# Rescheduling the first batch: earlier GpSimd row difference, later output-weight sums and bias adds, narrower use of the GpSimd DMA queue

A Trainium2 kernel in Tile, reviewed for correctness before it was run.

## The reference

~~~python
import numpy as np
import jax
import jax.numpy as jnp
def _softmax(x, axis=-1):
    return jax.nn.softmax(x, axis=axis)
def _gelu(x):
    return jax.nn.gelu(x, approximate=True)
def _silu(x):
    return jax.nn.silu(x)
def _sigmoid(x):
    return jax.nn.sigmoid(x)
def _layernorm(x, axis=-1, eps=1e-5):
    m = jnp.mean(x, axis=axis, keepdims=True)
    v = jnp.var(x, axis=axis, keepdims=True)
    return (x - m) / jnp.sqrt(v + eps)
def _scatter_add(tgt, idx, src, axis=0):
    return tgt.at[idx].add(src)
def _segment_sum(src, seg, n):
    return jax.ops.segment_sum(src, seg, n)
kernel_name = 'mk_adj_resnorm_d2_adj_512_a51daa'
def setup_inputs(seed: int = 0):
    np.random.seed(seed)
    _w = jnp.asarray
    def _rec_inputs():
        import jax
        import jax.numpy as jnp
        _gk = jax.random.key(seed)
        x = -0.0001117 + 0.9999 * jax.random.normal(jax.random.fold_in(_gk, 1), (32, 512, 512), jnp.float32)
        _a = jax.random.bernoulli(jax.random.fold_in(_gk, 2), 0.015625, (512, 512))
        _a = jnp.logical_or(_a, jnp.swapaxes(_a, -1, -2))
        _a = jnp.logical_or(_a, jnp.eye(512, dtype=bool))
        adj = _a.astype(jnp.int32)
        return x, adj
    x, adj = _rec_inputs()
    def _L0_gnn_setup():
        import jax, jax.numpy as jnp
        import numpy as np
        B, N, F, F1 = (1024, 75, 512, 256)
        NEG = -1000000000.0
        ALPHA = 0.2
        key = jax.random.key(seed)
        k1, k2, k3, k4 = jax.random.split(key, 4)
        X = jax.random.normal(k1, (B, N, F), dtype=jnp.float32)
        A = jax.random.randint(k2, (N, N), 0, 2, dtype=jnp.int32)
        W = jax.random.normal(k3, (F, F1), dtype=jnp.float32) * (1.0 / np.sqrt(F))
        a = jax.random.normal(k4, (2, F1, 1), dtype=jnp.float32) * (1.0 / np.sqrt(F1))
        return {'X': X, 'A': A, 'W': W, 'a': a}
    _L0_gnn_all = _L0_gnn_setup()
    _L0_gnn_in = {k: v for k, v in _L0_gnn_all.items() if k in ('W', 'a', )}
    del _L0_gnn_all
    def _L1_gnn_setup():
        import jax, jax.numpy as jnp
        import numpy as np
        D_MODEL = 512
        NUM_HEADS = 8
        D_HEAD = D_MODEL // NUM_HEADS
        B, N = (4, 2048)
        key = jax.random.key(seed)
        ks = jax.random.split(key, 10)
        s = 1.0 / np.sqrt(D_MODEL)
        inp = {'h': jax.random.normal(ks[0], (B, N, D_MODEL), dtype=jnp.float32), 'adj': jax.random.randint(ks[1], (N, N), 0, 2, dtype=jnp.int32), 'Wq': jax.random.uniform(ks[2], (D_MODEL, D_MODEL), jnp.float32, -s, s), 'bq': jax.random.uniform(ks[3], (D_MODEL,), jnp.float32, -s, s), 'Wk': jax.random.uniform(ks[4], (D_MODEL, D_MODEL), jnp.float32, -s, s), 'bk': jax.random.uniform(ks[5], (D_MODEL,), jnp.float32, -s, s), 'Wv': jax.random.uniform(ks[6], (D_MODEL, D_MODEL), jnp.float32, -s, s), 'bv': jax.random.uniform(ks[7], (D_MODEL,), jnp.float32, -s, s), 'Wo': jax.random.uniform(ks[8], (D_MODEL, D_MODEL), jnp.float32, -s, s), 'bo': jax.random.uniform(ks[9], (D_MODEL,), jnp.float32, -s, s)}
        return inp
    _L1_gnn_all = _L1_gnn_setup()
    _L1_gnn_in = {k: v for k, v in _L1_gnn_all.items() if k in ('Wq', 'bq', 'Wk', 'bk', 'Wv', 'bv', 'Wo', 'bo', )}
    del _L1_gnn_all
    return {
        "x": x,
        "adj": adj,
        "L0_gnn_W": _L0_gnn_in["W"],
        "L0_gnn_a": _L0_gnn_in["a"],
        "L1_gnn_Wq": _L1_gnn_in["Wq"],
        "L1_gnn_bq": _L1_gnn_in["bq"],
        "L1_gnn_Wk": _L1_gnn_in["Wk"],
        "L1_gnn_bk": _L1_gnn_in["bk"],
        "L1_gnn_Wv": _L1_gnn_in["Wv"],
        "L1_gnn_bv": _L1_gnn_in["bv"],
        "L1_gnn_Wo": _L1_gnn_in["Wo"],
        "L1_gnn_bo": _L1_gnn_in["bo"],
    }
def reference(x, adj, L0_gnn_W, L0_gnn_a, L1_gnn_Wq, L1_gnn_bq, L1_gnn_Wk, L1_gnn_bk, L1_gnn_Wv, L1_gnn_bv, L1_gnn_Wo, L1_gnn_bo):
    import jax
    import jax.numpy as jnp
    def _L0_gnn_ref(X, A, W, a):
        import jax, jax.numpy as jnp
        import numpy as np
        B, N, F, F1 = (1024, 75, 512, 256)
        NEG = -1000000000.0
        ALPHA = 0.2
        h = jnp.einsum('bnf,fo->bno', X, W)
        att_self = jnp.einsum('bno,od->bnd', h, a[0])
        att_neigh = jnp.einsum('bno,od->bnd', h, a[1])
        e = att_self + jnp.swapaxes(att_neigh, 1, 2)
        e = jax.nn.leaky_relu(e, ALPHA)
        adj = A.astype(h.dtype)
        e = e + NEG * (1.0 - adj)[None, :, :]
        alpha = jax.nn.softmax(e, axis=-1)
        out = jnp.einsum('bij,bjo->bio', alpha, h)
        return jnp.concatenate([out, h], axis=-1)
    def _L1_gnn_ref(h, adj, Wq, bq, Wk, bk, Wv, bv, Wo, bo):
        import jax, jax.numpy as jnp
        import numpy as np
        D_MODEL = 512
        NUM_HEADS = 8
        D_HEAD = D_MODEL // NUM_HEADS
        B, N = (4, 2048)
        b, n, _ = h.shape
        def split_heads(x):
            return x.reshape(b, n, NUM_HEADS, D_HEAD).transpose(0, 2, 1, 3)
        q = split_heads(h @ Wq.T + bq)
        k = split_heads(h @ Wk.T + bk)
        v = split_heads(h @ Wv.T + bv)
        scale = 1.0 / np.sqrt(D_HEAD)
        scores = jnp.einsum('bhqd,bhkd->bhqk', q, k) * scale
        mask = (adj == 0)[None, None, :, :]
        scores = jnp.where(mask, -jnp.inf, scores)
        attn = jax.nn.softmax(scores, axis=-1)
        out = jnp.einsum('bhqk,bhkd->bhqd', attn, v)
        out = out.transpose(0, 2, 1, 3).reshape(b, n, D_MODEL)
        return out @ Wo.T + bo
    x = _layernorm(x + _L0_gnn_ref(x, adj, L0_gnn_W, L0_gnn_a), axis=-1)
    x = _layernorm(x + _L1_gnn_ref(x, adj, L1_gnn_Wq, L1_gnn_bq, L1_gnn_Wk, L1_gnn_bk, L1_gnn_Wv, L1_gnn_bv, L1_gnn_Wo, L1_gnn_bo), axis=-1)
    return x
_drawn_inputs = setup_inputs
def setup_inputs(seed=0):
    import zlib
    import numpy as np
    out = dict(_drawn_inputs(seed))
    spreads = {}
    factors = {'L1_gnn_bq': 48.391, 'L1_gnn_bk': 64.0, 'L1_gnn_bv': 3.894}
    for name, (base, spread) in spreads.items():
        noise = np.random.default_rng([zlib.crc32(name.encode()), seed]).standard_normal(out[name].shape)
        drawn = base * np.exp(spread * noise) if base else spread * noise
        out[name] = jnp.asarray(drawn.astype(out[name].dtype))
    for name, factor in factors.items():
        out[name] = (out[name] * factor).astype(out[name].dtype)
    return out
~~~

## The kernel before

This version passed the check below.

~~~python
import math
from contextlib import ExitStack
import concourse.bass as bass
import concourse.tile as tile
from concourse import mybir
from concourse.masks import make_identity
from concourse._compat import with_exitstack
F32 = mybir.dt.float32
BF16 = mybir.dt.bfloat16
AF = mybir.ActivationFunctionType
ALU = mybir.AluOpType
P = 128
G = 32
EPS = 1e-5
ALPHA = 0.2
MASK0 = -(2.0**98)
MASKED = 5.0 * MASK0
MIN_INIT = 3e38
@with_exitstack
def kernel_body(
    ctx: ExitStack,
    tc: tile.TileContext,
    x: bass.AP,
    xt: bass.AP,
    adj: bass.AP,
    w: bass.AP,
    wt: bass.AP,
    a: bass.AP,
    wqt: bass.AP,
    wkt: bass.AP,
    wvt: bass.AP,
    wot: bass.AP,
    bq: bass.AP,
    bk: bass.AP,
    bv: bass.AP,
    bo: bass.AP,
    out: bass.AP,
):
    nc = tc.nc
    def _prelu(out, in_, bias):
        nc.scalar.activation(out, in_, AF.Identity, bias=bias)
        nc.vector.scalar_tensor_tensor(out, out, ALPHA, out, ALU.mult, ALU.max)
    B, N, F = x.shape
    F1 = w.shape[1]
    H = 8
    D = F // H
    NB = N // P
    FC = F // P
    PB = 9
    OC = F1 // P
    NP = H // 2
    SCALE = 1.0 / math.sqrt(D)
    assert math.frexp(SCALE)[0] == 0.5 and D == 64
    const = ctx.enter_context(tc.tile_pool(name="const", bufs=1))
    io = ctx.enter_context(tc.tile_pool(name="io", bufs=1))
    act = ctx.enter_context(tc.tile_pool(name="act", bufs=1))
    prob = ctx.enter_context(tc.tile_pool(name="prob", bufs=2))
    small = ctx.enter_context(tc.tile_pool(name="small", bufs=4))
    dram = ctx.enter_context(tc.tile_pool(name="dram", bufs=2, space=bass.MemoryType.DRAM))
    ps_s = ctx.enter_context(tc.tile_pool(name="ps_s", bufs=4, space=bass.MemoryType.PSUM))
    ps_m = ctx.enter_context(tc.tile_pool(name="ps_m", bufs=4, space=bass.MemoryType.PSUM))
    in_order = {
        mybir.EngineType.PE, mybir.EngineType.SP, mybir.EngineType.DVE,
        mybir.EngineType.Activation, mybir.EngineType.Pool,
    }
    ctx.enter_context(tc.manual_schedule(engines=in_order))
    ident = const.tile([P, P], F32, name="ident")
    make_identity(nc, ident)
    eps = const.tile([P, 1], F32, name="eps")
    nc.gpsimd.memset(eps, EPS)
    w_sb = const.tile([P, FC, 2 + F1], F32, name="w_sb")
    mask0t = const.tile([P, NB, N], BF16, name="mask0t")
    mask1 = const.tile([P, NB, N], BF16, name="mask1")
    wq_sb = const.tile([P, FC, F], F32, name="wq_sb")
    wk_sb = const.tile([P, FC, F], F32, name="wk_sb")
    wqx_sb = const.tile([P, 3, 2, 2, P], F32, name="wqx_sb")
    wkx_sb = const.tile([P, 3, 2, 2, P], F32, name="wkx_sb")
    wv_sb = const.tile([P, FC, F], F32, name="wv_sb")
    wvx_sb = const.tile([P, 3, 2, F // 2], F32, name="wvx_sb")
    wo_sb = const.tile([P, FC, F], F32, name="wo_sb")
    wox_sb = const.tile([P, 3, 2, F // 2], F32, name="wox_sb")
    bq_sb = const.tile([P, FC], F32, name="bq_sb")
    bqs_sb = const.tile([P, FC], F32, name="bqs_sb")
    bk_sb = const.tile([P, FC], F32, name="bk_sb")
    bv_sb = const.tile([P, FC], F32, name="bv_sb")
    bo_sb = const.tile([P, F], F32, name="bo_sb")
    st = {}
    def load_xt(b):
        if b == 1:
            xt_sb = act.tile([P, FC, N], F32, name="xt_1", tag="tx")
        else:
            xt_sb = prob.tile([P, FC, N], F32, name=f"xt_{b}", tag="et", bufs=1)
        src = xt[b].rearrange("(c p) n -> p c n", p=P)
        if b == 0:
            for i in range(NB):
                rows = slice(i * P, (i + 1) * P)
                nc.sync.dma_start(xt_sb[:, :, rows], src[:, :, rows])
        else:
            nc.sync.dma_start(xt_sb, src)
        st["xt", b] = xt_sb
    def load_x(b):
        x_sb = io.tile([P, NB, F], F32, name=f"x_{b}", tag="x", bufs=3)
        nc.sync.dma_start(x_sb, x[b].rearrange("(c p) f -> p c f", p=P))
        st["x1", b] = x_sb
    nc.sync.dma_start(w_sb[:, :, 2:], w.rearrange("(c p) o -> p c o", p=P))
    first = prob.tile([P, 8 * F], F32, name="first", tag="pt", bufs=1)
    wt_sb = first[:, : OC * F].rearrange("p (c f) -> p c f", c=OC)
    nc.sync.dma_start(wt_sb, wt.rearrange("(c p) f -> p c f", p=P))
    a_sb = const.tile([P, OC, 2], F32, name="a_sb")
    nc.sync.dma_start(a_sb, a)
    load_xt(0)
    adj_sb = prob.tile([P, NB, N], adj.dtype, name="adj_sb", tag="t", bufs=1)
    nc.sync.dma_start(adj_sb, adj.rearrange("(c p) n -> p c n", p=P))
    load_x(0)
    for dst, src in ((wq_sb, wqt), (wk_sb, wkt), (wv_sb, wvt)):
        nc.sync.dma_start(dst, src.rearrange("(c p) d -> p c d", p=P))
    load_xt(1)
    adjp_sb = act.tile([P, NB, N], adj.dtype, name="adjp_sb", tag="x1t")
    for g in range(4):
        nc.sync.dma_start(
            adjp_sb[g * G : (g + 1) * G],
            adj[g * P : (g + 1) * P].rearrange("(i q) n -> q i n", q=G),
        )
    nc.sync.dma_start(wo_sb, wot.rearrange("(c p) d -> p c d", p=P))
    load_x(1)
    nc.gpsimd.dma_start(bq_sb, bq)
    nc.gpsimd.dma_start(bk_sb, bk)
    with nc.allow_non_contiguous_dma(reason="512 numbers, once"):
        nc.gpsimd.dma_start(bv_sb, bv.rearrange("(c p) -> p c", p=P))
    nc.gpsimd.dma_start(bo_sb, bo.partition_broadcast(P))
    pa = ps_m.tile([P, FC, 2], F32, name="pa", tag="m")
    for c in range(FC):
        for o in range(OC):
            nc.tensor.matmul(
                pa[:, c, :],
                wt_sb[:, o, c * P : (c + 1) * P],
                a_sb[:, o, :],
                start=(o == 0),
                stop=(o == OC - 1),
            )
    nc.vector.tensor_copy(w_sb[:, :, :2], pa)
    def masks0():
        mask0 = prob.tile([P, NB, N], BF16, name="mask0", tag="rows", bufs=1)
        st["mask0"] = mask0
        maskf = first[:, 4 * F :].rearrange("p (c n) -> p c n", c=NB)
        for c in range(NB):
            nc.vector.tensor_scalar(
                maskf[:, c, :], adj_sb[:, c, :], -1.0, -MASK0, ALU.add, ALU.mult
            )
            nc.vector.tensor_scalar(
                mask0[:, c, :], maskf[:, c, :], MASKED / MASK0, None, ALU.mult
            )
        for j in range(NB):
            pm = ps_m.tile([P, N], F32, name=f"pm_{j}", tag="m")
            for i in range(NB):
                nc.tensor.transpose(
                    pm[:, i * P : (i + 1) * P], maskf[:, i, j * P : (j + 1) * P], ident
                )
            if j % 2 == 0:
                nc.vector.tensor_copy(mask0t[:, j, :], pm)
            else:
                nc.scalar.copy(mask0t[:, j, :], pm)
    def masks1():
        for c in range(NB):
            nc.vector.tensor_scalar(
                mask1[:, c, :].rearrange("p (g i q) -> p i g q", g=4, i=NB),
                adjp_sb[:, c, :].rearrange("p (i g q) -> p i g q", g=4, i=NB),
                0.0,
                MASKED,
                ALU.is_equal,
                ALU.mult,
            )
    def weight_sums():
        for c in range(FC):
            nc.scalar.activation(wq_sb[:, c, :], wq_sb[:, c, :], AF.Identity, scale=SCALE)
        pairs = "p c (s i d) -> p i c s d"
        for w_t, x_t, view, s in (
            (wq_sb, wqx_sb, pairs, 2),
            (wk_sb, wkx_sb, pairs, 2),
            (wv_sb, wvx_sb, "p c (s i d) -> p i c (s d)", 1),
        ):
            v = w_t.rearrange(view, s=s, i=2)
            lo, hi = slice(0, FC // 2), slice(FC // 2, FC)
            a11, a21 = v[:, 0, lo], v[:, 1, lo]
            a12, a22 = v[:, 0, hi], v[:, 1, hi]
            s1, s2, s4 = (x_t[:, i] for i in range(3))
            nc.vector.tensor_tensor(s1, a21, a22, ALU.add)
            nc.scalar.activation(a22, a22, AF.Identity, scale=-1.0)
            nc.vector.tensor_tensor(s2, s1, a11, ALU.subtract)
            yield
            nc.vector.tensor_tensor(s4, a12, s2, ALU.subtract)
            nc.vector.tensor_tensor(a21, a11, a21, ALU.subtract)
            yield
    def output_quarters():
        v = wo_sb.rearrange("p c (i d) -> p i c d", i=2)
        lo, hi = slice(0, FC // 2), slice(FC // 2, FC)
        return v[:, 0, lo], v[:, 0, hi], v[:, 1, lo], v[:, 1, hi]
    def output_sums():
        a11, a12, a21, a22 = output_quarters()
        s1, s2, s4 = (wox_sb[:, i] for i in range(3))
        nc.gpsimd.tensor_tensor(s1, a21, a22, ALU.add)
        nc.gpsimd.tensor_tensor(s2, s1, a11, ALU.subtract)
        nc.gpsimd.tensor_tensor(s4, a12, s2, ALU.subtract)
        nc.gpsimd.tensor_tensor(a21, a11, a21, ALU.subtract)
        nc.scalar.activation(a22, a22, AF.Identity, scale=-1.0)
    def output_weights():
        a11, _, a21, a22 = output_quarters()
        nc.gpsimd.tensor_tensor(a21, a11, a21, ALU.subtract)
        nc.scalar.activation(a22, a22, AF.Identity, scale=-1.0)
    def matmul_f(ps, lhs, rhs):
        for c in range(FC):
            nc.tensor.matmul(ps, lhs(c), rhs(c), start=(c == 0), stop=(c == FC - 1))
    def psum(name):
        return ps_m.tile([P, N], F32, name=name, tag="m")
    def ln_stats(z, key, i):
        if ("ln", key) not in st:
            st["ln", key] = (
                small.tile([P, NB, 2], F32, name=f"mv_{key}", tag="mv", bufs=3),
                small.tile([P, NB], F32, name=f"rstd_{key}", tag="rstd", bufs=3),
            )
        mv, _ = st["ln", key]
        stats = small.tile([P, 6], F32, name=f"stats_{key}_{i}", tag="stats")
        nc.vector.bn_stats(stats, z[:, i, :])
        nc.vector.bn_aggr(mv[:, i, :], stats)
    def ln_root(key, tiles=range(NB)):
        mv, rstd = st["ln", key]
        lo, hi = tiles[0], tiles[-1] + 1
        nc.scalar.activation(rstd[:, lo:hi], mv[:, lo:hi, 1], AF.Sqrt, bias=eps)
    def ln_inverse(key, tiles=range(NB)):
        _, rstd = st["ln", key]
        lo, hi = tiles[0], tiles[-1] + 1
        nc.vector.reciprocal(rstd[:, lo:hi], rstd[:, lo:hi])
    def ln_norm(z, key, i):
        mv, rstd = st["ln", key]
        nc.vector.tensor_scalar(
            z[:, i, :],
            z[:, i, :],
            mv[:, i, 0:1],
            rstd[:, i : i + 1],
            ALU.subtract,
            ALU.mult,
        )
    def layernorm(z, key, tiles):
        for i in tiles:
            ln_stats(z, key, i)
        ln_root(key, tiles)
        ln_inverse(key, tiles)
        for i in tiles:
            ln_norm(z, key, i)
    def minus_max(out, scores, mask, least):
        nc.vector.tensor_tensor_reduce(
            out=out,
            in0=scores,
            in1=mask,
            scale=-1.0,
            scalar=MIN_INIT,
            op0=ALU.add,
            op1=ALU.min,
            accum_out=least,
        )
    def transpose_blocks(t, i, src):
        nc.vector.transpose(
            t[:, :, :, i, :].rearrange("p r c q -> p c r q"),
            src.rearrange("p (c r k) -> p c r k", r=4, k=G),
        )
    def move_one(dst, t):
        for g in range(4):
            for r in range(4):
                nc.sync.dma_start(
                    dst[r * G : (r + 1) * G, g], t[g * G : (g + 1) * G, r]
                )
    def move_pair(dst, t, queues):
        for g in range(4):
            for r in range(4):
                queues[(4 * g + r) % len(queues)].dma_start(
                    dst[r * G : (r + 1) * G, g], t[g * G : (g + 1) * G, r]
                )
    def row_of(column, ps):
        for i in range(NB):
            nc.tensor.transpose(
                ps[:, i * P : (i + 1) * P], column(i).to_broadcast([P, P]), ident
            )
    def l0_project(b, i):
        if i == 0:
            h_sb = act.tile([P, NB, F1 + 3], F32, name=f"h_{b}", tag="h")
            nc.gpsimd.memset(h_sb[:, :, F1 + 2 :], 1.0)
            st["h", b] = h_sb
        xt_sb, h_sb = st["xt", b], st["h", b]
        ph = ps_m.tile([P, 2 + F1], F32, name=f"ph_{b}_{i}", tag="m")
        matmul_f(ph, lambda c: xt_sb[:, c, i * P : (i + 1) * P], lambda c: w_sb[:, c, :])
        nc.scalar.copy(h_sb[:, i, : F1 + 2], ph)
    def l0_add_h(b):
        h_sb, z = st["h", b], st["x1", b]
        for i in range(NB):
            nc.gpsimd.tensor_tensor(
                z[:, i, F1:], z[:, i, F1:], h_sb[:, i, 2 : F1 + 2], ALU.add
            )
    def l0_columns(b):
        h_sb = st["h", b]
        att = small.tile([P, 2, NB], F32, name=f"att_{b}", tag="att", bufs=2)
        nc.scalar.copy(att, h_sb[:, :, 0:2].rearrange("p i k -> p k i"))
        d = dram.tile([2, P, NB], F32, name=f"d_att_{b}", tag="datt")
        nc.sync.dma_start(d.rearrange("k p i -> p k i"), att)
        rows = prob.tile([P, 2, P, NB], F32, name=f"rows_{b}", tag="rows", bufs=1)
        nc.sync.dma_start(rows, d.partition_broadcast(P))
        st["rows", b] = rows
    def l0_maxima(b):
        h_sb = st["h", b]
        least = small.tile([P, NB], F32, name=f"least0_{b}", tag="least0", bufs=2)
        if b == 0:
            pn, mask = psum("pn"), st["mask0"]
            row_of(lambda i: h_sb[:, i, 1:2], pn)
        else:
            pn, mask = prob.tile([P, N], F32, name=f"pn_{b}", tag="p", bufs=PB), mask1
            nc.gpsimd.tensor_copy(
                pn.rearrange("p (g i q) -> p g i q", g=4, i=NB),
                st["rows", b][:, 1].rearrange("p (g q) i -> p g i q", g=4),
            )
        for i in range(NB):
            junk = prob.tile([P, N], F32, name=f"junk_{b}_{i}", tag="p", bufs=PB)
            minus_max(junk, pn, mask[:, i, :], least[:, i : i + 1])
        if b == 0:
            nc.vector.tensor_tensor(least, h_sb[:, :, 0], least, ALU.subtract)
            leaky(least)
        st["least", b] = least
    def leaky(t):
        nc.vector.scalar_tensor_tensor(t, t, ALPHA, t, ALU.mult, ALU.max)
    def l0_write(b):
        d = dram.tile([P, NB], F32, name=f"d_least_{b}", tag="dleast")
        nc.sync.dma_start(d, st["least", b])
        st["least", b] = d
    def l0_read(b):
        nc.sync.dma_start(
            st["rows", b][:, 1], st["least", b].partition_broadcast(P)
        )
    def l0_row(b):
        rows = st["rows", b]
        row = prob.tile([P, N], F32, name=f"row_{b}", tag="p", bufs=PB)
        nc.gpsimd.tensor_tensor(
            row.rearrange("p (i g q) -> p i g q", i=NB, g=4),
            rows[:, 0].rearrange("p (g q) i -> p i g q", g=4),
            rows[:, 1].rearrange("p (i q) g -> p i g q", i=NB),
            ALU.subtract,
        )
        st["row", b] = row
    def l0_scores(b, tiles=range(NB)):
        h_sb = st["h", b]
        if b == 0:
            pself = psum("pself")
            row_of(lambda i: h_sb[:, i, 0:1], pself)
        else:
            pself = st["rows", b][:, 0].rearrange("p q i -> p i q")
        if 0 in tiles:
            st["et", b] = prob.tile([P, NB, N], F32, name=f"et_{b}", tag="et", bufs=1)
        et = st["et", b]
        for j in tiles:
            e = et[:, j, :] if b == 0 else et[:, j, :].rearrange("p (i q) -> p i q", i=NB)
            _prelu(e, pself, h_sb[:, j, 1:2])
            engine = nc.vector if b == 0 and j >= 2 else nc.gpsimd
            engine.tensor_tensor(et[:, j, :], et[:, j, :], mask0t[:, j, :], ALU.add)
    def l0_row_first():
        most, row = st["least", 0], psum("pl")
        row_of(lambda i: most[:, i : i + 1], row)
        st["row", 0] = row
    def l0_weights(b):
        et, row = st["et", b], st["row", b]
        for j in range(NB):
            nc.vector.tensor_tensor(et[:, j, :], et[:, j, :], row, ALU.subtract)
            nc.scalar.activation(et[:, j, :], et[:, j, :], AF.Exp)
    def l0_values(b, i):
        h_sb, z = st["h", b], st["x1", b]
        et = st["et", b]
        po = ps_m.tile([P, F1 + 1], F32, name=f"po_{b}_{i}", tag="m")
        for j in range(NB):
            nc.tensor.matmul(
                po,
                et[:, j, i * P : (i + 1) * P],
                h_sb[:, j, 2:],
                start=(j == 0),
                stop=(j == NB - 1),
            )
        inv = small.tile([P, 1], F32, name=f"inv0_{b}_{i}", tag="inv0", bufs=2)
        nc.vector.reciprocal(inv, po[:, F1:])
        nc.vector.scalar_tensor_tensor(
            z[:, i, :F1], po[:, :F1], inv, z[:, i, :F1], ALU.mult, ALU.add
        )
    def x1_blocks(b):
        z = st["x1", b]
        t = act.tile([P, 4, FC, NB, G], F32, name=f"x1t_b_{b}", tag="tx", bufs=1)
        for i in range(NB):
            transpose_blocks(t, i, z[:, i, :])
        x1t = act.tile([P, 4, FC, NB * G], F32, name=f"x1t_{b}", tag="x1t")
        move_one(x1t.rearrange("p g c (i q) -> p g c i q", i=NB), t)
        st["x1t", b] = x1t
    def x1_first():
        z = st["x1", 0]
        x1t = act.tile([P, 4, FC, NB * G], F32, name="x1t_0", tag="x1t")
        for i in range(NB):
            px = psum(f"px_{i}")
            for c in range(FC):
                cols = slice(c * P, (c + 1) * P)
                nc.tensor.transpose(px[:, cols], z[:, i, cols], ident)
            nc.scalar.copy(
                x1t[:, :, :, i * G : (i + 1) * G].rearrange("p g c q -> p c g q"),
                px.rearrange("p (c g q) -> p c g q", c=FC, g=4),
            )
        st["x1t", 0] = x1t
    def x1_sums(b, engine):
        x1t = st["x1t", b]
        tx = act.tile([P, 4, 2, FC // 2, NB * G], F32, name=f"tx_{b}", tag="tx")
        b11, b12 = x1t[:, 0:2, 0:2], x1t[:, 2:4, 0:2]
        b21, b22 = x1t[:, 0:2, 2:4], x1t[:, 2:4, 2:4]
        t1, t2, t3, t4 = (tx[:, i] for i in range(4))
        engine.tensor_tensor(t1, b12, b11, ALU.subtract)
        engine.tensor_tensor(t3, b22, b12, ALU.subtract)
        engine.tensor_tensor(t2, b22, t1, ALU.subtract)
        engine.tensor_tensor(t4, t2, b21, ALU.subtract)
        st["tx", b] = tx
    def add_bias(b):
        z = st["x1", b]
        for i in range(NB):
            nc.gpsimd.tensor_tensor(z[:, i, :], z[:, i, :], bo_sb, ALU.add)
    def project_two(b, s):
        x1t, tx = st["x1t", b], st["tx", b]
        half = N // 2
        def product(ps, weights, moving, start=True):
            for k in range(2):
                for c in range(FC // 2):
                    nc.tensor.matmul(
                        ps[:, k * half : (k + 1) * half],
                        weights(k, c),
                        moving(c),
                        start=start and k == 0 and c == 0,
                        stop=c == FC // 2 - 1,
                        skip_group_check=True,
                    )
        def a_(i, f):
            cols = slice((2 * s + i) * P, (2 * s + i + 1) * P)
            return lambda k, c: (wq_sb, wk_sb)[k][:, 2 * f + c, cols]
        def s_(i):
            return lambda k, c: (wqx_sb, wkx_sb)[k][:, i, c, s, :]
        def b_(f, j):
            return lambda c: x1t[:, 2 * j : 2 * j + 2, 2 * f + c, :]
        def t_(i):
            return lambda c: tx[:, i, :, c, :]
        def copy(ps, name):
            t = prob.tile([P, N], F32, name=f"{name}_{b}_{s}", tag="p", bufs=PB)
            nc.scalar.copy(t, ps)
            return t
        out = []
        for i in range(2):
            t = act.tile([P, 2, N], F32, name=f"qk_{b}_{2 * s + i}", tag="qk", bufs=2)
            st["qk", b, 2 * s + i] = t
            out.append(t)
        def result(i, j, ps, other):
            for k, bias in enumerate((bqs_sb, bk_sb)):
                cols = slice(k * half, (k + 1) * half)
                nc.vector.scalar_tensor_tensor(
                    out[i][:, k, j * half : (j + 1) * half],
                    ps[:, cols],
                    bias[:, 2 * s + i : 2 * s + i + 1],
                    other[:, cols],
                    ALU.add,
                    ALU.add,
                )
        b1, b3, b4 = (psum(f"pw{i}_{b}_{s}") for i in (1, 3, 4))
        product(b1, a_(0, 0), b_(0, 0))
        p1 = copy(b1, "p1")
        product(b3, s_(0), t_(0))
        p5 = copy(b3, "p5")
        product(b4, a_(1, 0), t_(2))
        p7 = copy(b4, "p7")
        nc.gpsimd.tensor_tensor(p7, p7, p5, ALU.add)
        b2 = psum(f"pw2_{b}_{s}")
        product(b2, a_(0, 1), b_(1, 0))
        yield
        result(0, 0, b2, p1)
        product(b1, s_(1), t_(1), start=False)
        u2 = copy(b1, "u2")
        yield
        result(1, 1, b1, p7)
        product(b3, s_(2), b_(1, 1), start=False)
        yield
        result(0, 1, b3, u2)
        product(b4, a_(1, 1), t_(3), start=False)
        yield
        result(1, 0, b4, u2)
    def project_v(b):
        x1t, tx = st["x1t", b], st["tx", b]
        half = F // 2
        def product(ps, columns, weights, start=True):
            for k in range(2):
                for c in range(FC // 2):
                    nc.tensor.matmul(
                        ps[:, k * half : (k + 1) * half],
                        columns(k, c),
                        weights(c),
                        start=start and k == 0 and c == 0,
                        stop=c == FC // 2 - 1,
                        skip_group_check=True,
                    )
        def a_(i, f):
            cols = slice(i * half, (i + 1) * half)
            return lambda c: wv_sb[:, 2 * f + c, cols]
        def s_(i):
            return lambda c: wvx_sb[:, i, c, :]
        def b_(f, j):
            return lambda k, c: x1t[:, 2 * j + k, 2 * f + c, :]
        def t_(i):
            return lambda k, c: tx[:, i, k, c, :]
        def copy(ps, name):
            t = prob.tile([P, N], F32, name=f"{name}_{b}_v", tag="p", bufs=PB)
            nc.scalar.copy(t, ps)
            return t
        out = []
        for j in range(2):
            v = act.tile([P, 2, F], F32, name=f"v_{b}_{j}", tag="v", bufs=2)
            st["v", b, j] = v
            out.append(v)
        def result(i, j, ps, other):
            nc.vector.tensor_tensor(
                out[j][:, :, i * half : (i + 1) * half],
                ps.rearrange("p (k d) -> p k d", k=2),
                other.rearrange("p (k d) -> p k d", k=2),
                ALU.add,
            )
        b1 = psum(f"pv1_{b}")
        product(b1, b_(0, 0), a_(0, 0))
        p1 = copy(b1, "p1")
        yield
        b3, b4 = psum(f"pv3_{b}"), psum(f"pv4_{b}")
        product(b3, t_(0), s_(0))
        p5 = copy(b3, "p5")
        product(b4, t_(2), a_(1, 0))
        p7 = copy(b4, "p7")
        nc.gpsimd.tensor_tensor(p7, p7, p5, ALU.add)
        product(b1, t_(1), s_(1), start=False)
        u2 = copy(b1, "u2")
        b2 = psum(f"pv2_{b}")
        product(b2, b_(1, 0), a_(0, 1))
        product(b3, b_(1, 1), s_(2), start=False)
        product(b4, t_(3), a_(1, 1), start=False)
        yield
        result(0, 0, b2, p1)
        result(0, 1, b3, u2)
        result(1, 1, b1, p7)
        result(1, 0, b4, u2)
    def head_scores(b, hp, i):
        qk = st["qk", b, hp]
        if i == 0:
            st["t", b, hp] = prob.tile(
                [P, 4, 2, FC, NB, G], F32, name=f"t_{b}_{hp}", tag="t", bufs=1
            )
            st["tot", b, hp] = small.tile(
                [P, 2, NB], F32, name=f"tot_{b}_{hp}", tag="total", bufs=3
            )
        t, total = st["t", b, hp], st["tot", b, hp]
        pss = []
        for j in range(2):
            rows = slice(j * D, (j + 1) * D)
            ps = ps_s.tile([P, N], F32, name=f"ps_{b}_{hp}_{i}_{j}", tag="s")
            nc.tensor.matmul(
                ps, qk[rows, 0, i * P : (i + 1) * P], qk[rows, 1, :], start=True, stop=True
            )
            pss.append(ps)
        for j in range(2):
            name = f"{b}_{hp}_{i}_{j}"
            p = prob.tile([P, N], F32, name=f"p_{name}", tag="p", bufs=PB)
            least = small.tile([P, 1], F32, name=f"least_{name}", tag="least", bufs=6)
            minus_max(p, pss[j], mask1[:, i, :], least)
            nc.scalar.activation(
                p, p, AF.Exp, bias=least, scale=-1.0, accum_out=total[:, j, i : i + 1]
            )
            st.setdefault(("p", b, hp), []).append((j, i, p))
    def head_blocks(b, hp, queues=(nc.sync,)):
        t, total = st.pop(("t", b, hp)), st.pop(("tot", b, hp))
        for j, i, p in st.pop(("p", b, hp)):
            transpose_blocks(t[:, :, j], i, p)
        nc.vector.reciprocal(total, total)
        d = dram.tile([2, P, NB], F32, name=f"d_tot_{b}_{hp}", tag="dtot")
        nc.sync.dma_start(d.rearrange("j p i -> p j i"), total)
        st["inv", b, hp] = d
        pt = prob.tile([P, 4, 2, FC, NB, G], F32, name=f"pt_{b}_{hp}", tag="pt", bufs=1)
        move_pair(pt, t, queues)
        st["pt", b, hp] = pt
    def head_inverse(b, hp):
        d = st["inv", b, hp]
        inv = act.tile([P, P, NB], F32, name=f"inv_{b}_{hp}", tag="inv")
        for j in range(2):
            nc.gpsimd.dma_start(inv[j * D : (j + 1) * D], d[j].partition_broadcast(D))
        st["inv", b, hp] = inv
    def head_values(b, hp, bank=None):
        pt, inv = st.pop(("pt", b, hp)), st.pop(("inv", b, hp))
        po = (bank or psum)(f"pav_{b}_{hp}")
        for c in range(NB):
            for j in range(2):
                head = 2 * hp + j
                nc.tensor.matmul(
                    po[j * D : (j + 1) * D, :],
                    st["v", b, c // 2][:, c % 2, head * D : (head + 1) * D],
                    pt[:, :, j, c, :, :].rearrange("p g i q -> p g (i q)"),
                    start=(c == 0),
                    stop=(c == NB - 1),
                )
        if hp % 2 == 0:
            st["ot", b, hp // 2] = act.tile(
                [P, 2, N], F32, name=f"ot_{b}_{hp // 2}", tag="ot", bufs=3
            )
        ot = st["ot", b, hp // 2][:, hp % 2]
        nc.vector.tensor_tensor(
            ot.rearrange("p (g i q) -> p g i q", g=4, i=NB),
            po.rearrange("p (g i q) -> p g i q", g=4, i=NB),
            inv.rearrange("p (g q) i -> p g i q", g=4),
            ALU.mult,
        )
    def finish_seven(b):
        z = st["x1", b]
        half = F // 2
        ots = [st["ot", b, f] for f in range(2)]
        def quarter(f, j):
            return ots[f][:, :, j * 2 * P : (j + 1) * 2 * P]
        def product(ps, columns, weights, start=True):
            for k in range(2):
                for c in range(FC // 2):
                    nc.tensor.matmul(
                        ps[:, k * half : (k + 1) * half],
                        columns[:, c, k * P : (k + 1) * P],
                        weights(c),
                        start=start and k == 0 and c == 0,
                        stop=c == FC // 2 - 1,
                        skip_group_check=True,
                    )
        def a_(i, f):
            cols = slice(i * half, (i + 1) * half)
            return lambda c: wo_sb[:, 2 * f + c, cols]
        def s_(i):
            return lambda c: wox_sb[:, i, c, :]
        def copy(ps, name):
            t = prob.tile([P, N], F32, name=f"{name}_{b}_o", tag="p", bufs=PB)
            nc.scalar.copy(t, ps)
            return t
        def add(engine, i, j, term):
            to = z[:, 2 * j : 2 * j + 2, i * half : (i + 1) * half]
            engine.tensor_tensor(
                to, to, term.rearrange("p (k d) -> p k d", k=2), ALU.add
            )
        b11, b12, b21, b22 = (quarter(f, j) for f, j in ((0, 0), (0, 1), (1, 0), (1, 1)))
        b2, b3 = psum(f"pf2_{b}"), psum(f"pf3_{b}")
        product(b2, b21, a_(0, 1))
        product(b3, b22, s_(2))
        yield
        add(nc.vector, 0, 0, b2)
        add(nc.vector, 0, 1, b3)
        yield
        to = prob.tile([P, 2, N], F32, name=f"to_{b}", tag="rows", bufs=1)
        t1, t2, t3, t4 = b12, b22, to[:, :, : 2 * P], b21
        nc.gpsimd.tensor_tensor(t3, b22, b12, ALU.subtract)
        nc.gpsimd.tensor_tensor(t1, b12, b11, ALU.subtract)
        nc.gpsimd.tensor_tensor(t2, b22, t1, ALU.subtract)
        nc.gpsimd.tensor_tensor(t4, t2, b21, ALU.subtract)
        yield
        b1 = psum(f"pf1_{b}")
        product(b1, b11, a_(0, 0))
        yield
        add(nc.vector, 0, 0, b1)
        yield
        b4, b5 = psum(f"pf4_{b}"), psum(f"pf5_{b}")
        product(b1, t2, s_(1), start=False)
        u2 = copy(b1, "u2")
        product(b4, t3, a_(1, 0))
        p7 = copy(b4, "p7")
        add(nc.gpsimd, 0, 1, u2)
        add(nc.gpsimd, 1, 0, u2)
        yield
        product(b5, t1, s_(0))
        product(b4, t4, a_(1, 1), start=False)
        yield
        add(nc.vector, 1, 1, b5)
        add(nc.vector, 0, 1, b5)
        add(nc.gpsimd, 1, 1, u2)
        add(nc.gpsimd, 1, 1, p7)
        add(nc.vector, 1, 0, b4)
    def finish(b, i, chunks=range(FC)):
        if 0 in chunks:
            st["pf", b, i] = psum(f"pf_{b}_{i}")
        ps, z = st["pf", b, i], st["x1", b]
        for c in chunks:
            nc.tensor.matmul(
                ps,
                st["ot", b, c // 2][:, c % 2, i * P : (i + 1) * P],
                wo_sb[:, c, :],
                start=(c == 0),
                stop=(c == FC - 1),
            )
        if FC - 1 not in chunks:
            return
        nc.vector.tensor_tensor(z[:, i, :], ps, z[:, i, :], ALU.add)
        o = out[b].rearrange("(c p) f -> p c f", p=P)
        layernorm(z, f"1_{b}_{i}", [i])
        nc.sync.dma_start(o[:, i, :], z[:, i, :])
    def out_stats(b):
        z, key = st["x1", b], f"1_{b}"
        for i in range(NB):
            ln_stats(z, key, i)
    def out_norm(b):
        z, key = st["x1", b], f"1_{b}"
        mv, rstd = st["ln", key]
        ln_inverse(key)
        shift = small.tile([P, NB], F32, name=f"shift_{b}", tag="shift", bufs=2)
        nc.vector.scalar_tensor_tensor(
            shift, mv[:, :, 0], -1.0, rstd, ALU.mult, ALU.mult
        )
        for i in range(NB):
            nc.scalar.activation(
                z[:, i, :],
                z[:, i, :],
                AF.Identity,
                bias=shift[:, i : i + 1],
                scale=rstd[:, i : i + 1],
            )
    def store(b):
        nc.sync.dma_start(out[b].rearrange("(c p) f -> p c f", p=P), st["x1", b])
    def l0_norm(b, tiles=range(NB)):
        z, key = st["x1", b], f"0_{b}"
        ln_inverse(key, tiles)
        for i in tiles:
            ln_norm(z, key, i)
    def steps(todo):
        for _ in todo:
            pass
    for i in range(NB):
        l0_project(0, i)
    masks0()
    l0_maxima(0)
    l0_scores(0)
    l0_add_h(0)
    l0_row_first()
    l0_weights(0)
    nc.vector.tensor_scalar(bqs_sb, bq_sb, SCALE, None, ALU.mult)
    sums = weight_sums()
    next(sums)
    next(sums)
    for i in range(NB):
        l0_values(0, i)
        ln_stats(st["x1", 0], "0_0", i)
        ln_root("0_0", [i])
        if i > 0:
            l0_norm(0, [i - 1])
    l0_norm(0, [NB - 1])
    next(sums)
    next(sums)
    masks1()
    l0_project(1, 0)
    l0_project(1, 1)
    x1_first()
    l0_project(1, 2)
    l0_project(1, 3)
    l0_columns(1)
    x1_sums(0, nc.vector)
    steps(sums)
    steps(project_two(0, 0))
    l0_maxima(1)
    l0_write(1)
    l0_read(1)
    def l0_output(b):
        for i in range(NB):
            l0_values(b, i)
            ln_stats(st["x1", b], f"0_{b}", i)
        ln_root(f"0_{b}")
    def output_bias():
        pb = psum("pb")
        matmul_f(
            pb, lambda c: bv_sb[:, c : c + 1].to_broadcast([P, P]), lambda c: wo_sb[:, c, :]
        )
        nc.vector.tensor_tensor(bo_sb, pb, bo_sb, ALU.add)
    before = None
    for b in range(B):
        more = b < B - 1
        seven = finish_seven(b - 1) if b > 0 else None
        for hp in range(NP):
            head_scores(b, hp, 0)
            head_scores(b, hp, 1)
            if hp == 0:
                values = project_v(b)
                next(values)
                if more:
                    l0_scores(b + 1, [0, 1])
            elif hp == 1:
                if b == 0:
                    l0_output(1)
                else:
                    if more:
                        l0_weights(b + 1)
                    next(seven)
            elif hp == 2:
                if b > 0:
                    next(seven)
                if b > 0 and more:
                    add_bias(b + 1)
            else:
                if b > 0:
                    if not more:
                        steps(seven)
                        output_weights()
                    out_stats(b - 1)
                if b + 2 < B:
                    for i in range(NB):
                        l0_project(b + 2, i)
                    l0_columns(b + 2)
                if b > 0:
                    ln_root(f"1_{b - 1}")
            head_scores(b, hp, 2)
            head_scores(b, hp, 3)
            if b > 0 and hp in (1, 2):
                next(seven)
            if b > 0 and hp == 3:
                out_norm(b - 1)
            queues = [nc.sync]
            if b == 0 or not more:
                queues.append(nc.gpsimd)
            if not more and hp == 3:
                queues.append(nc.scalar)
            head_blocks(b, hp, queues)
            if before is not None:
                head_values(*before)
            if hp == 0:
                if more:
                    l0_row(b + 1)
                    leaky(st["row", b + 1])
                next(values)
                head_inverse(b, 0)
                if more:
                    l0_add_h(b + 1)
                    l0_scores(b + 1, [2, 3])
                steps(values)
                if b == 0:
                    l0_weights(1)
            elif hp == 1:
                head_inverse(b, 1)
                if b > 0:
                    next(seven)
                if b > 0 and more:
                    l0_output(b + 1)
                if b + 2 < B:
                    load_xt(b + 2)
                two = project_two(b, 1)
                if more:
                    l0_norm(b + 1)
                steps(two)
                if more:
                    x1_blocks(b + 1)
            elif hp == 2:
                if b == 0:
                    output_bias()
                    output_sums()
                    add_bias(0)
                    add_bias(1)
                else:
                    next(seven)
                    if more:
                        steps(seven)
                head_inverse(b, 2)
                if more:
                    x1_sums(b + 1, nc.gpsimd)
            else:
                if b + 2 < B:
                    l0_maxima(b + 2)
                    l0_write(b + 2)
                if b > 0:
                    store(b - 1)
                if b + 2 < B:
                    l0_read(b + 2)
                    load_x(b + 2)
                if more:
                    steps(project_two(b + 1, 0))
                head_inverse(b, 3)
            before = (b, hp)
    b = B - 1
    for i in range(NB):
        finish(b, i, range(FC - 1))
    head_values(b, 3, lambda name: ps_s.tile([P, N], F32, name=name, tag="s"))
    for i in range(NB):
        finish(b, i, [FC - 1])
def kernel(
    x,
    adj,
    L0_gnn_W,
    L0_gnn_a,
    L1_gnn_Wq,
    L1_gnn_bq,
    L1_gnn_Wk,
    L1_gnn_bk,
    L1_gnn_Wv,
    L1_gnn_bv,
    L1_gnn_Wo,
    L1_gnn_bo,
):
    import numpy as np
    import concourse.bacc as bacc
    from concourse.bass_utils import run_bass_kernel_spmd
    x, adj, W, a, Wq, bq, Wk, bk, Wv, bv, Wo, bo = (
        np.asarray(v)
        for v in (
            x, adj, L0_gnn_W, L0_gnn_a, L1_gnn_Wq, L1_gnn_bq, L1_gnn_Wk, L1_gnn_bk,
            L1_gnn_Wv, L1_gnn_bv, L1_gnn_Wo, L1_gnn_bo,
        )
    )
    laid_out = {
        "x": x,
        "xt": x.transpose(0, 2, 1),
        "adj": adj,
        "w": W,
        "wt": W.T,
        "a": a.reshape(2, -1, P).transpose(2, 1, 0),
        "wqt": Wq.T,
        "wkt": Wk.T,
        "wvt": Wv.T,
        "wot": Wo.T,
        "bq": bq.reshape(-1, P).T,
        "bk": bk.reshape(-1, P).T,
        "bv": bv,
        "bo": bo,
    }
    nc = bacc.Bacc("TRN2", target_bir_lowering=False, num_devices=1)
    arrays, args = {}, []
    for name, v in laid_out.items():
        v = np.ascontiguousarray(v)
        arrays[f"in_{name}_dram"] = v
        args.append(
            nc.dram_tensor(
                f"in_{name}_dram", v.shape, mybir.dt.from_np(v.dtype), kind="ExternalInput"
            ).ap()
        )
    args.append(nc.dram_tensor("out_0_dram", x.shape, F32, kind="ExternalOutput").ap())
    with tile.TileContext(nc) as tc:
        kernel_body(tc, *args)
    r = run_bass_kernel_spmd(nc, [arrays], core_ids=[0])
    return r.results[0]["out_0_dram"]
~~~

## The change

The change rebalances GpSimd work around the first batch of the pipelined loop. The row difference for batch 1 is issued earlier, before that batch's first score tiles. The sums over the output weights and the bias adds for batches 0 and 1 move from the third head pair to the fourth, closer to where they are needed. The probability moves use the GpSimd DMA queue only in the later head pairs of the first and last batches, so in the earlier head pairs their descriptor work no longer sits in front of GpSimd arithmetic.

~~~diff
--- before.py
+++ after.py
@@ -782,8 +782,10 @@
             head_scores(b, hp, 1)
             if hp == 0:
                 values = project_v(b)
                 next(values)
+                if b == 0:
+                    l0_row(1)
                 if more:
                     l0_scores(b + 1, [0, 1])
             elif hp == 1:
                 if b == 0:
@@ -802,8 +804,11 @@
                     if not more:
                         steps(seven)
                         output_weights()
                     out_stats(b - 1)
+                else:
+                    output_sums()
+                    add_bias(0)
                 if b + 2 < B:
                     for i in range(NB):
                         l0_project(b + 2, i)
                     l0_columns(b + 2)
@@ -815,18 +820,19 @@
                 next(seven)
             if b > 0 and hp == 3:
                 out_norm(b - 1)
             queues = [nc.sync]
-            if b == 0 or not more:
+            if hp == 2 and b == 0 or hp >= 2 and not more:
                 queues.append(nc.gpsimd)
             if not more and hp == 3:
                 queues.append(nc.scalar)
             head_blocks(b, hp, queues)
             if before is not None:
                 head_values(*before)
             if hp == 0:
+                if b > 0 and more:
+                    l0_row(b + 1)
                 if more:
-                    l0_row(b + 1)
                     leaky(st["row", b + 1])
                 next(values)
                 head_inverse(b, 0)
                 if more:
@@ -851,11 +857,8 @@
                     x1_blocks(b + 1)
             elif hp == 2:
                 if b == 0:
                     output_bias()
-                    output_sums()
-                    add_bias(0)
-                    add_bias(1)
                 else:
                     next(seven)
                     if more:
                         steps(seven)
@@ -873,8 +876,10 @@
                     load_x(b + 2)
                 if more:
                     steps(project_two(b + 1, 0))
                 head_inverse(b, 3)
+                if b == 0:
+                    add_bias(1)
             before = (b, hp)
     b = B - 1
     for i in range(NB):
         finish(b, i, range(FC - 1))
~~~

## The check

The check is the build for the chip, then a run in the instruction-level simulator with its race detector on. The run must end, and the outputs must be finite and agree with the reference within bounds. The ways it can end:

A. it passes
B. a data race: two accesses to the same memory (SBUF, PSUM or DRAM) that nothing orders, a PSUM bank conflict among them
C. a semaphore race: a wait that different increments can meet, or an increment or clear that is not ordered with a wait and can change what the wait sees
D. deadlock or hang: instructions wait on each other for ever, whether the build finds the cycle, the simulator stops, or the run times out
E. NaN or inf turns up in an output or on the way
F. wrong values: finite, but they differ from the reference by more than the check allows
G. a read of memory that was never written or still holds another tile's data, or an access out of bounds
H. the build refuses the kernel: no space, an operand or instruction that the hardware rules do not allow, or a check of the builder such as low-precision accumulation
I. the chip stops the program with an error

## The review, before the run

All five engines are named in `manual_schedule(engines=in_order)`. Each engine therefore keeps program order, and Tile adds only semaphores and slot waits. The main risk of moving code is a slot whose release lies behind its own waiter.

**Tag `"p"`, `bufs=PB`, `PB = 9` (least trusted).** This tag is shared by the head-score tiles, the `p1/p5/p7/u2` copies, `pn`, `junk` and `row`.

On entry to b=0, hp=0, the copies of `project_two(0, 0)` and the tiles of `l0_maxima(1)` have had their last accesses, so all nine slots can come free. First writes then follow in this order:
- `head_scores(0,0,0)` and `head_scores(0,0,1)` write two `p` tiles each, so 4 are live. They are last read by `transpose_blocks` in `head_blocks`.
- `next(values)` runs `p1 = copy(b1, "p1")`, making 5. Its reader is `result(0, 0, b2, p1)`, in the last segment of `project_v`.
- The new `l0_row(1)` writes `row`, making 6. It is read by `leaky(st["row", b + 1])` after `head_blocks`, and by `l0_weights(1)` after `steps(values)`.
- `l0_scores(1, [0, 1])` takes no `p` slot.
- `head_scores(0,0,2)` makes 8. `head_scores(0,0,3)` needs two more, making 10.

The tenth tile is `p_0_0_3_1`, first written by `minus_max` on VectorE. The possible releases are the eight-tile transpose loop, the `p1` result and the `row` uses. Every one of them needs a VectorE instruction that comes later in the same ordered stream. VectorE waits for a slot that only its own later work can free.

In the old code `l0_row` followed `head_blocks`, so the peak was 8 + `p1` = 9, exactly `PB`. For b > 0 it still sits there, and the peak stays 9.

Could the GpSimd write of `row` slip behind the scores and escape the cycle? No: tiles of one tag take their first writes in code order, so `row` holds its slot before the tiles of `head_scores(0,0,2)`. `PB` is unchanged and no other tag was substituted.

**Other moves checked**
- `rows_1`: `l0_read(1)` is issued before the loop, so the earlier `l0_row(1)` still has a traced producer. The `pn` copy that reads `rows[:, 1]` precedes that DMA write. Safe as data.
- `wo_sb`: `output_bias()` still reads the original weights at hp=2. `output_sums()` changes `a21` and `a22` at hp=3. The first `finish_seven(0)` product comes at b=1, hp=1. Safe.
- `bo_sb`: written by VectorE in `output_bias()`, read by both `add_bias` calls afterwards. Safe.
- `x1` of batch 0: `x1_first()` reads it long before `add_bias(0)`, and `finish_seven(0)` adds to it in b=1. Safe.
- `x1` of batch 1: `x1_blocks(1)` at hp=1 precedes `add_bias(1)` at the end of hp=3. The next writer is in b=2. Safe.
- Queue condition: Python groups it as `(hp == 2 and b == 0) or (hp >= 2 and not more)`. The DMA skill page says all issuing queues feed the same 16 engines, and Tile orders by completion. Safe.
- `row` for b > 0: `l0_row(b + 1)` still precedes `leaky`. Batch 1's row is set in the early call, so there is no missing key.
- PSUM: `ps_s` and `ps_m` allocation order is untouched, and accumulation groups are unchanged.
- Shapes, dtypes and numerics: no operand changes. Each bias is still added once per batch.

Ten live tiles in nine slots, with VectorE order fixed, is a closed cycle that the build's scheduling should report.

Chances: A 6%, B 1%, C 1%, D 88%, E 0.5%, F 1%, G 1%, H 1%, I 0.5%.

Forecast: D.

## The result

The version deadlocked.

~~~text
DeadlockException: Deadlock detected!
Tile p_0_0_3_1_527 (needed by I-529, InstCustomDveAnt from kernel.py::251) is waiting for a slot of tag 'p' of pool 'prob' (bufs=9); all of that tag's slots are held by p1_0_v_496, p_0_0_0_0_469, p_0_0_0_1_473, p_0_0_1_0_481, p_0_0_1_1_485, p_0_0_2_0_511, p_0_0_2_1_515, p_0_0_3_0_523, row_1_498.
If the tiles on a line above must be live at the same time, raise bufs= for their tag or give some of them another tag.
  line 940, in kernel: with tile.TileContext(nc) as tc:
~~~

## The repair

A later version passed the same check. Against the failing version:

~~~diff
--- before.py
+++ after.py
@@ -783,8 +783,6 @@
             if hp == 0:
                 values = project_v(b)
                 next(values)
-                if b == 0:
-                    l0_row(1)
                 if more:
                     l0_scores(b + 1, [0, 1])
             elif hp == 1:
@@ -829,9 +827,8 @@
             if before is not None:
                 head_values(*before)
             if hp == 0:
-                if b > 0 and more:
+                if more:
                     l0_row(b + 1)
-                if more:
                     leaky(st["row", b + 1])
                 next(values)
                 head_inverse(b, 0)
~~~

## Which parts matter

Each of these was run through the same check:

- only the part of the repair at lines 832 to 834 (from `if b > 0 and more:`) of the failing version: passed the check

## Why

The fault is the lifetime of one tile of tag `"p"`. The change calls `l0_row(1)` in b=0, hp=0, right after `next(values)`, and limits the later call to `if b > 0 and more:`. The tile named `row_1` is therefore first written before the second half of the head scores. Its readers stay behind `head_blocks`: `leaky(st["row", b + 1])`, then the subtract in `l0_weights(1)`.

The slots fill in code order in that trip:
- `head_scores(b, hp, 0)` and `head_scores(b, hp, 1)` take four.
- `p1 = copy(b1, "p1")` in the first segment of `project_v` takes the fifth.
- The early `l0_row(1)` takes the sixth.
- `head_scores(b, hp, 2)` takes two, which makes eight.
- `head_scores(b, hp, 3)` takes the ninth for j=0 and needs a tenth for j=1.

`PB = 9`, so the tile for i=3, j=1 finds no slot. The tool names it as the waiter, `p_0_0_3_1_527`. The nine holders it lists are the seven earlier score tiles, `p1_0_v_496` and `row_1_498`.

The waiter's first write is the `tensor_tensor_reduce` in `minus_max`, on VectorE. In code order, every access that would free a holder comes after it:
- The seven score tiles are last read by `transpose_blocks` inside `head_blocks`.
- `p1` is read by `result(0, 0, b2, p1)` in the last segment of `project_v`.
- `row_1` is last read by the VectorE subtract in `l0_weights(1)`.

All of these are VectorE instructions, and `in_order` includes `mybir.EngineType.DVE`. VectorE thus waits for slots that only its own later instructions can free. Before the change, `l0_row` followed `head_blocks`, so the scores ended with eight tiles plus `p1`, which is nine.

The repair has two parts, and the run of parts separates them. The part at lines 832 to 834 makes `l0_row(b + 1)` run after `head_blocks` for every batch that has a successor, b=0 included. That part alone passed, with the early call still in place.

The code explains this. The second call allocates a new tile and overwrites `st["row", 1]`, so `leaky` and `l0_weights(1)` use the new one. The early tile then has no reader. Its only access is its own GpSimd write, after which its slot can go to the tenth tile. The second row tile comes after the transposes, which free score slots.

Calling `l0_row(1)` early is therefore not enough to deadlock. The early write together with the late reads is. Lines 832 to 834 cure the fault, because no row tile is held across the scores any longer.

Deleting `if b == 0:` / `l0_row(1)` is not needed to pass. With the late call back, it only drops a row difference that nobody uses. By reading, deleting it without restoring the late call would leave `st["row", 1]` unset when `leaky` asks for it; not run.

The moved `output_sums()` and `add_bias` calls and the narrower GpSimd queue condition stay in the repaired version, which passed, and none of them takes a slot of tag `"p"`. The message suggests two remedies, raising `bufs` (here `PB` to 10) or another tag for some tiles. Neither was run. Added up from the tile shapes, the SBUF pools already take about 207.6 KiB per partition, and the Trainium skill's page on SBUF gives roughly 208 KiB as usable, so room for a tenth 2 KiB slot is doubtful. The explanation of the part run rests on the code; the run itself reports only a pass.

## On a chip

No program reaches a chip, because the exception is raised at `with tile.TileContext(nc) as tc:`, before the run starts. By the code the cycle is real and not a checker's scruple: VectorE in program order with nine slots could never reach the instructions that free one.

## The review in hindsight

The review was right in letter, cause and count. What decided it was counting the tag `"p"` in first-write order through b=0, hp=0: "`head_scores(0,0,3)` needs two more, making 10", set against `PB = 9`. It then checked that each possible release "needs a VectorE instruction that comes later in the same ordered stream". It named `p_0_0_3_1` as the tile that would wait, and the tool named the same tile.

Its comparison with the old place, "8 + `p1` = 9, exactly `PB`", showed that the earlier version had no slot to spare. It also listed the uses of `row` as one of the releases. Those late uses matter: the part run keeps the early call and passes once they read a later tile.

## What to carry to other kernels

When a call that allocates a tile moves earlier and its readers stay where they are, count the live tiles of that tag again, in first-write order, up to the last read. Compare the count with `bufs`, and include temporaries from other helpers that share the tag. Where it exceeds `bufs`, see whether any holder can be freed without an instruction that sits behind the waiter on the same in-order engine or depends on the waiter through another engine. In the part run the early tile's last access was its own write, ahead of the waiter in code order, and that version passed.
